# A change to a kernel

A Trainium2 kernel in raw Bass. Each change is traced through the code before it is run; then its result is given, and at the end why.

## The inputs

From the reference program:

~~~python
kernel_name = 'mk_prb_d4_jaxref_r8_578ae8'
~~~

The reference program's inputs, by name, type and shape:

~~~text
L0_attn_x: float32 [8, 512, 128]
L0_attn_Wq: float32 [128, 128]
L0_attn_bq: float32 [128]
L0_attn_Wk: float32 [128, 128]
L0_attn_bk: float32 [128]
L0_attn_Wv: float32 [128, 128]
L0_attn_bv: float32 [128]
L0_attn_temperature: float32 [16, 1, 1]
L0_ffn_w_gate: int32 [384, 128]
L0_ffn_w_up: int32 [384, 128]
L0_ffn_w_down: int32 [128, 384]
L1_attn_Wq: float32 [128, 128]
L1_attn_bq: float32 [128]
L1_attn_Wk: float32 [128, 128]
L1_attn_bk: float32 [128]
L1_attn_Wv: float32 [128, 128]
L1_attn_bv: float32 [128]
L1_attn_Wo: float32 [128, 128]
L1_attn_bo: float32 [128]
L1_ffn_r1_w: float32 [64, 134]
L1_ffn_r1_b: float32 [64]
L1_ffn_r2_w: float32 [32, 64]
L1_ffn_w_up: float32 [32, 512, 128]
L1_ffn_w_down: float32 [32, 128, 256]
L1_ffn_a_up: float32 [16, 256, 128]
L1_ffn_a_down: float32 [16, 128, 128]
L2_attn_Wq: float32 [128, 128]
L2_attn_Wk: float32 [128, 128]
L2_attn_Wv: float32 [128, 128]
L2_attn_Wm1: float32 [32, 128]
L2_attn_bm1: float32 [32]
L2_attn_Wm2: float32 [16, 32]
L2_attn_bm2: float32 [16]
L2_attn_Wproj: float32 [128, 128]
L2_attn_Wfc: float32 [512, 128]
L2_attn_Wcp: float32 [128, 512]
L2_ffn_w_g: float32 [8, 128]
L2_ffn_c_fc: float32 [8, 128, 512]
L2_ffn_c_proj: float32 [8, 512, 128]
L3_attn_Wq: float32 [128, 128]
L3_attn_Wk: float32 [128, 128]
L3_attn_Wv: float32 [128, 128]
L3_attn_Wb: float32 [128, 4]
L3_attn_conv_q_w: float32 [128, 4]
L3_attn_conv_k_w: float32 [128, 4]
L3_attn_conv_v_w: float32 [128, 4]
L3_attn_ms_w3: float32 [128, 3]
L3_attn_ms_w15: float32 [128, 15]
L3_attn_ms_w31: float32 [128, 31]
L3_attn_kernel_mix_w: float32 [96, 32]
L3_attn_channel_mixer_w: float32 [128, 128]
L3_attn_fusion_w1: float32 [140, 256]
L3_attn_fusion_b1: float32 [256]
L3_attn_fusion_w2: float32 [256, 12]
L3_attn_fusion_b2: float32 [12]
L3_attn_o_norm_w: float32 [32]
L3_attn_Wo: float32 [128, 128]
L3_ffn_v_first: float32 [4, 256, 128]
L3_ffn_capital_shares: float32 [3]
L3_ffn_ln1_w: float32 [128]
L3_ffn_ln1_b: float32 [128]
L3_ffn_ln2_w: float32 [128]
L3_ffn_ln2_b: float32 [128]
L3_ffn_Wr: float32 [128, 128]
L3_ffn_Wv: float32 [128, 128]
L3_ffn_Wo: float32 [128, 128]
L3_ffn_Ws: float32 [128, 128]
L3_ffn_K_rwkv: float32 [2, 128, 512]
L3_ffn_V_rwkv: float32 [2, 512, 128]
L3_ffn_conf_rwkv: float32 [2, 128]
L3_ffn_W1: float32 [128, 128]
L3_ffn_W2: float32 [128, 128]
L3_ffn_W3: float32 [128, 128]
L3_ffn_conf_trans: float32 [128]
L3_ffn_w_diff: float32 [128]
L3_ffn_W_aff: float32 [128, 3]
L3_ffn_W_bridge: float32 [128, 128]
~~~

## The kernel

This version passes the check below. Parts that the changes do not touch are left out, as marked.

~~~python
import itertools
from contextlib import ExitStack
import numpy as np
import concourse.bass as bass
from concourse import mybir
F32 = mybir.dt.float32
I32 = mybir.dt.int32
U32 = mybir.dt.uint32
BF16 = mybir.dt.bfloat16
F16 = mybir.dt.float16
ALU = mybir.AluOpType
ACT = mybir.ActivationFunctionType
# ... lines 13 to 15 left out
NTOK = NB * T
H0 = 16
HD = C // H0
EPS = 1e-5
class Core:
    def __init__(self, nc, ctx):
        self.nc, self.ctx, self.sems = nc, ctx, []
    def sb(self, name, shape, dt=F32):
        return self.ctx.enter_context(self.nc.sbuf_tensor(name, shape, dt))
    def ps(self, name, shape, dt=F32):
        return self.ctx.enter_context(self.nc.psum_tensor(name, shape, dt))
    def sem(self, name):
        self.sems.append(self.nc.alloc_semaphore(name))
        return self.sems[-1]
    def recycle_sems(self):
        self.nc.clear_and_free_semaphores(self.sems)
        self.nc.all_engine_barrier()
        self.sems = []
def pair_statistics(v, g, src, b):
    for n in range(b * R // 2, (b + 1) * R // 2):
        m = v.bn_stats(g.stats[:, n].rearrange("p s k -> p (s k)"),
                       src[:, b, 2 * n - b * R:2 * n - b * R + 2].rearrange("p s c -> p c s"))
    return m
def layer_norm(nc, g, tag, src, dst, dst_T, scale=1.0, bias=None, by_row=False, ahead=None):
    ctx = ExitStack()
    with ctx:
        k = Core(nc, ctx)
        stats = g.stats
        var, std, rstd = (k.sb(f"ln{tag}_{n}", [128, NB * R // 2, 2]) for n in ("var", "std", "rstd"))
        ps = k.ps(f"ln{tag}_ps", [128, 3, T])
        var_ready, std_ready, rstd_ready, xn_ready, last_ready, turned, copied = (g.sem(f"ln{tag}_{n}") for n in (
            "var_ready", "std_ready", "rstd_ready", "xn_ready", "last_ready", "turned", "copied"))
        def normalise(eng, b, r):
# ... lines 49 to 55 stand in the diff
                    ahead(sp)
            @block.vector
            def _(v):
                v.tensor_scalar(var[:], stats[:, :, :, 2:3].rearrange("p n s o -> p n (s o)"),
                                1.0 / C, EPS, ALU.mult, ALU.add).then_inc(var_ready, 1)
                v.wait_ge(std_ready, 1)
                v.reciprocal(rstd[:], std[:]).then_inc(rstd_ready, 1)
                v.drain()
                for b in range(NB):
                    for r in range(R - 1):
                        m = normalise(v, b, r)
                    m.then_inc(xn_ready, 1)
            @block.gpsimd
# ... lines 69 to 125 left out
def attention0(nc, g, w, ahead):
    ctx = ExitStack()
    with ctx:
# ... lines 129 to 138 left out
        FIRST = 2
        NSP = 2 * 3 * 16
        temp_bk = k.sb("a0_temp_bk", [128, C])
        parts_next = k.sb("a0_parts_next", [128, 3, 2 * T], BF16)
        c1 = ExitStack()
        with c1:
            k1 = Core(nc, c1)
            KV = k1.sb("a0_KV", [128, 2, 2 * T])
            rest = k1.sb("a0_rest", [128, 2, 2 * T])
            parts = [k1.sb("a0_parts", [128, 3, 2 * T], BF16), parts_next]
            ps = [k1.ps(f"a0_proj{i}", [128, 3, T]) for i in range(2)]
            S = {n: g.sem(f"a0p_{n}") for n in (
# ... lines 151 to 157 stand in the diff
                    sp.wait_ge(S["parts_ready"], 1)
                    spill_left(sp, rows_k[0], parts[0][:, :, 0:T], spilled)
                    spill_right(sp, rows_v[0], parts[0][:, :, T:2 * T], spilled)
                    sp.wait_ge(spilled, NSP)
                    load(sp, 0, 0)
                @block.tensor
                def _(pe):
                    pe.wait_ge(g.a0_loaded, 7 * 16)
                    for b in range(FIRST):
                        s = b % 2
                        xr = g.XT[:, b].rearrange("c (r p) -> c r p", r=R)
                        for n, W in enumerate((Wk, Wv)):
# ... lines 170 to 173 left out
                def _(v):
# ... lines 175 to 195 left out
                    for b in range(FIRST):
                        second(b)
                        if b + 1 < FIRST:
# ... lines 199 to 201 left out
                def _(a):
# ... lines 203 to 206 left out
                    first(0)
                    for b in range(FIRST):
                        s = b % 2
                        a.wait_ge(S["projected"], b + 1)
                        a.activation(QT[:, b], ps[s][:, 2].rearrange("c (r p) -> c r p", r=R), ACT.Identity,
                                     bias=bq[:]).then_inc(S["q_read"], 1)
                        a.wait_ge(S["second_rest"], b + 1)
                        a.copy(parts[b][:, 1], rest[:, s]).then_inc(S["second_cast"], 1)
                        if b + 1 < FIRST:
                            first(b + 1)
                @block.gpsimd
                def _(pool):
                    for b in range(FIRST):
                        pool.wait_ge(S["third_rest"], b + 1)
                        pool.tensor_copy(parts[b][:, 2], rest[:, b % 2]).then_inc(S["parts_ready"], 1)
        NU = H0 * R // 2
        NRD = NU // 4
        NE = 16
        QS = k.sb("a0_QS", [C, R, 4 * 128])
        E = k.sb("a0_E", [128, NE, 2, T])
        nmax, Z, rZ = (k.sb(f"a0_{n}", [128, 2, 2, 2, 2]) for n in ("nmax", "Z", "rZ"))
        ps_s = [k.ps(f"a0_scores{i}", [128, 2, T]) for i in range(3)]
        ps_turns = [k.ps(f"a0_turn{i}", [128, T]) for i in range(2)]
        KV, rest = k.sb("a0_KV_next", [128, 2 * T]), k.sb("a0_rest_next", [128, 2 * T])
        parts = parts_next
        S = {n: g.sem(f"a0_{n}") for n in (
            "scores_ready", "max_ready", "exp_ready", "scale_ready", "used", "added",
            "k_made", "k_read", "v_made", "kv_ready", "q_made", "q_read", "parts_ready", "spilled")}
        def unit(u):
            rd, n = divmod(u, 4)
            i, rr = divmod(rd, 2)
            r1, q = divmod(n, 2)
            return rd, i, 2 * rr + r1, r1, q
        def batches(body):
            for b in range(NB):
                body(b, b % 2, b > 0)
        def bank(b, u):
            return ps_s[(b * NU + u) % 3]
        def out_bank(b):
# ... lines 246 to 252 stand in the diff
                for b in range(1, NB):
                    n = b - FIRST + 1
                    if n > 0:
                        sp.wait_ge(S["parts_ready"], n)
                    spill_left(sp, rows_k[b], parts[:, :, 0:T], S["spilled"])
                    spill_right(sp, rows_v[b], parts[:, :, T:2 * T], S["spilled"])
                    sp.wait_ge(S["spilled"], b * NSP)
                    if n > 0:
                        sp.wait_ge(S["scores_ready"], (b - 1) * NU)
                    load(sp, b, b % 2)
            @block.gpsimd
            def _(pool):
                for b in range(FIRST, NB):
                    n = b - FIRST + 1
# ... lines 267 to 276 left out
                    pool.tensor_copy(parts[:, 2], rest[:]).then_inc(S["parts_ready"], 1)
            @block.vector
            def _(v):
# ... lines 280 to 299 left out
                def take_k(n):
                    ps_p = next_bank(n - 1)
                    v.wait_ge(S["k_made"], n)
                    if n > 1:
                        v.wait_ge(S["parts_ready"], n - 1)
# ... lines 305 to 315 left out
                def body(b, s, has_prev):
                    for u in range(NU):
# ... lines 318 to 324 left out
                        if u == 13 and b + FIRST < NB:
                            take_k(b + 1)
                        if u == 19 and b + FIRST < NB:
# ... lines 328 to 332 left out
            def _(a):
                def body(b, s, has_prev):
                    for u in range(NU):
                        rd, i, r, r1, q = unit(u)
                        if u == 25 and b + FIRST < NB:
                            a.wait_ge(S["q_made"], b + 1)
                            a.activation(QT[:, b + FIRST], next_bank(b)[:].rearrange("c (r p) -> c r p", r=R), ACT.Identity,
# ... lines 340 to 349 left out
            def _(pe):
# ... lines 351 to 376 left out
                def next_rows(b, u):
                    ps_p, x = next_bank(b), g.XT[:, b + FIRST]
# ... lines 379 to 400 left out
                def body(b, s, has_prev):
                    for u in range(NU):
                        scores(b, s, u, has_prev)
                        if u >= 8:
                            if u == 8 and has_prev:
                                if b - 1 + FIRST < NB:
# ... lines 407 to 412 left out
                        if b + FIRST < NB:
# ... lines 414 to 416 left out
                    for part in range(4):
                        outputs(NB - 1, 1, rd, part)
def ffn0(nc, g, w, ahead):
    NH = 3
    ctx = ExitStack()
    with ctx:
        k = Core(nc, ctx)
        wi = g.f0_weights
        wf = [k.sb(f"f0_wf{n}", [C, NH * 128]) for n in range(3)]
        sig = k.sb("f0_sig", [128, NH, T])
        Hd = k.sb("f0_H", [128, 2, NH, T])
        ps_g = k.ps("f0_g", [128, NH, T])
# ... lines 429 to 435 stand in the diff
            @block.vector
            def _(v):
                v.wait_ge(g.f0_loaded, 48)
                for n in range(3):
                    v.tensor_copy(wf[n][:], wi[n][:])
                v.drain()
                for n in range(3):
                    m = v.tensor_scalar(wf[n][:], wf[n][:], float(np.float32(1.0 / 127.0)), None, ALU.mult)
                m.then_inc(S["weights"], 1)
                def add(b):
                    v.wait_ge(S["out"], b + 1)
                    xb = g.X[:, b].rearrange("p r c -> p (r c)")
# ... lines 448 to 507 left out
    S = {n: g.sem(f"a1p_{n}") for n in ("projected", "evicted", "v_done", "v_read", "mixed", "rotated", "rested", "cast")}
# ... lines 509 to 610 left out
def attend1(nc, g, A, P, batches, move, ahead, Y, got, weight):
    SCALE = float(1.0 / np.sqrt(HD))
    KR = HD * TERMS
    max_rows, V1, nmax, maxT, max_rest, max_parts, OZ, rZ, rZw, S = (P[n] for n in (
        "max_rows", "V1", "nmax", "maxT", "max_rest", "max_parts", "OZ", "rZ", "rZw", "sems"))
# ... lines 616 to 621 left out
    with ctx:
# ... lines 623 to 644 left out
                if later(m, u)[0] < NMH:
                    next_slot("first", *later(m, u))
                if u == TURN:
                    next_slot("turn", m)
                if u == SPREAD and m:
                    next_slot("spread", m)
        next_slot("turn", NMH)
        next_slot("spread", NMH)
        next_slot("project", NMH)
        def slot_bank(n):
            return ps_f[n % 2]
        def unit(u):
# ... lines 657 to 663 stand in the diff
                    sp.wait_ge(S["max_split"], m + 1)
                    if m:
                        sp.wait_ge(S["max_moved"], m * 32)
                    sp.dma_start(max_rows.rearrange("n p s -> p n s"), max_parts[:]).then_inc(S["max_spilled"], 16)
                    sp.wait_ge(S["max_spilled"], m * 16 + 16)
                    for x in range(2):
                        sp.dma_start(Qh[64 * x + KR:64 * x + KR + 3, s, 4 * hf:4 * hf + 4],
                                     max_rows.rearrange("n (x p r) s -> x n p (r s)", x=2, r=R)[x]
                                     ).then_inc(S["max_moved"], 16)
                if opens:
                    max_to_rows(0, 0, 0)
                for b in batches:
# ... lines 676 to 998 left out
    v.drain()
    v.tensor_tensor(f, f, slot, ALU.add)
    v.drain()
    v.tensor_scalar(f, f, -1.0, None, ALU.add)
    v.drain()
    v.tensor_copy(idx_put, f)
    v.drain()
def turn_rows(nc, g, tag, src, dst, E, beside=None):
    ctx = ExitStack()
    with ctx:
        k = Core(nc, ctx)
        ps = [k.ps(f"{tag}_turned{i}", [E, T]) for i in range(3)]
# ... lines 1011 to 1017 stand in the diff
                    if b >= 3:
                        pe.wait_ge(read_v if b % 2 == 0 else read_a, (b - 3) // 2 + 1)
                    for r in range(R):
                        m = pe.transpose(ps[b % 3][:, r * 128:(r + 1) * 128], src[:, b, r], g.ident[:])
                    m.then_inc(turned, 1)
            @block.scalar
            def _(a):
                for b in range(0, NB, 2):
                    a.wait_ge(turned, b + 1)
                    out, in_ = spread(b)
                    a.copy(out, in_).then_inc(read_a, 1)
            @block.vector
# ... lines 1030 to 1038 left out
def route1(nc, g, w, tops, idx_put, idx_get, ahead, A, weights, weights_loaded, rows):
# ... lines 1040 to 1043 left out
    with ctx:
# ... lines 1045 to 1055 left out
        with c1:
            k1 = Core(nc, c1)
            r1a, r1b = k1.sb("f1_r1a", [C, 64]), k1.sb("f1_r1b", [6, 64])
            b1, r2 = k1.sb("f1_b1", [64, 1]), k1.sb("f1_r2", [64, NE])
            stats = k1.sb("f1_stats", [128, NT, 6])
            bst = k1.sb("f1_bst", [128, NT // 2, 2, 3])
            tmp = k1.sb("f1_tmp", [128, NT, C])
            stT = k1.sb("f1_stT", [6, 2, T])
            hT = k1.sb("f1_hT", [64, 2, T])
            ps_h = [k1.ps(f"f1_ps_h{i}", [64, T]) for i in range(2)]
            ps_t = [k1.ps(f"f1_ps_t{i}", [6, T]) for i in range(2)]
            ps_l = [k1.ps(f"f1_ps_l{i}", [128, R, NE]) for i in range(2)]
            S = {n: g.sem(f"f1_{n}") for n in ("loaded", "abs_ready", "sums", "roots", "stats_ready", "turned", "stT_ready",
# ... lines 1069 to 1075 stand in the diff
                        sp.dma_start(t[:], w[n]).then_inc(S["loaded"], 16)
                    ahead(sp)
                @block.vector
                def _(v):
                    def col(n, ts=slice(0, NT)):
                        return stats[:, ts, n:n + 1].rearrange("p t o -> p (t o)")
                    def moment(n):
                        return bst[:, :, :, n:n + 1].rearrange("p n s o -> p (n s o)")
                    for n in range(NT // 2):
                        v.bn_stats(bst[:, n].rearrange("p s k -> p (s k)"), xn[:, 2 * n:2 * n + 2].rearrange("p s c -> p c s"))
                    v.drain()
                    v.tensor_copy(col(0), moment(1))
                    v.tensor_tensor(q[:], moment(1), moment(1), ALU.mult)
# ... lines 1089 to 1160 left out
                        hidden(b)
                        if b:
                            logits(b - 1)
                    logits(NB - 1)
        SH = [128, NT, NE]
        J = projection1(nc, g, k, weights, weights_loaded, rows)
        product, evict, cast, mix, rotate, remain, add_v, spill, landed = (J[n] for n in (
            "product", "evict", "cast", "mix", "rotate", "remain", "add_v", "spill", "landed"))
        EARLY = 9
        c2 = ExitStack()
        with c2:
            k2 = Core(nc, c2)
# ... lines 1173 to 1179 stand in the diff
                    v.drain()
                    v.tensor_tensor(P[:], P[:], bc(q[:], SH), ALU.subtract).then_inc(sub, 1)
                    v.wait_ge(ex, 1)
                    v.tensor_reduce(sum4[:], P[:].rearrange("p t (n l) -> p t l n", l=4), AX.X, ALU.add)
                    v.drain()
                    v.tensor_reduce(sum2[:], sum4[:].rearrange("p t (m l) -> p t m l", l=2), AX.X, ALU.add)
                    v.drain()
                    v.tensor_reduce(q[:], sum2[:], AX.X, ALU.add)
                    v.drain()
                    v.reciprocal(tops[0][:], q[:])
                    v.wait_ge(weights_loaded, 4 * 16)
                    add_v(v, 0)
# ... lines 1192 to 1220 left out
        with c3:
# ... lines 1222 to 1231 left out
            turn_rows(nc, g, "f1_score", P[:].rearrange("p (b r) e -> p b r e", r=R), ST, NE, first_rotation)
            SQ, eqm = (k3.sb(f"f1_{n}", [128, LQ]) for n in ("SQ", "eqm"))
            pre, D = (room[:, 2 * n:2 * n + 2].rearrange("p b t -> p (b t)") for n in range(2))
            D_tok = room[:, 4:6].rearrange("p b t -> p (b t)").rearrange("p (b r e) -> p b r e", b=NB, r=R)
            fold, before = k3.sb("f1_fold", [128, 128]), k3.sb("f1_before", [128, 128])
            base = k3.sb("f1_base", [128, 1])
            fold_half, cnt_half = k3.sb("f1_fold_half", [128, 128], F16), k3.sb("f1_cnt_half", [128, 1], F16)
            cand = k3.sb("f1_cand", [128, 1], I32)
            cnt, need, off = (k3.sb(f"f1_{n}", [128, 1]) for n in ("cnt", "need", "off"))
            ps_c = k3.ps("f1_ps_c", [128, 4])
            ps_d = k3.ps("f1_ps_d", [128, 2, R, 128])
            small = ps_d[:, 0, 0].bitcast(I32)
# ... lines 1244 to 1250 stand in the diff
                        sp.dma_start(SQ[32 * p:32 * p + 32], ST[:, 2 * p:2 * p + 2].rearrange("e b t -> e (b t)")
                                     ).then_inc(S["spread"], 16)
                    for t, n in ((fold, "fold"), (before, "before"), (base, "L1_base")):
                        sp.dma_start(t[:], w[n]).then_inc(S["spread"], 16)
                    spill(sp, 0)
                    spill(sp, 1)
                    landed(sp, 0)
                    A["load"](sp, 0, 0, 0)
                    A["load"](sp, 0, 0, 1)
                    A["load_v"](sp, 0, 0)
                    spill(sp, 2)
                    landed(sp, 1)
# ... lines 1263 to 1397 left out
def experts1(nc, g, E, ye, stored):
    NE, CAP = 32, int(1.25 * NTOK / 32)
    HALF = CAP // 2
    NL = NL1
    ctx = ExitStack()
    with ctx:
        k = Core(nc, ctx)
        xe, rows_loaded = E["xe"], E["rows_loaded"]
        up, down, aup, adown = E["up"], E["down"], E["aup"], E["adown"]
        xT = k.sb("f1_xT", [C, 2, CAP])
        sg = k.sb("f1_sg", [128, 2, 3, CAP])
        hd = k.sb("f1_hd", [128, 2, 3, CAP])
        ps_x = k.ps("f1_ps_x", [C, 2, 512])
        ps_g = k.ps("f1_ps_g", [128, 2, 512])
# ... lines 1412 to 1418 stand in the diff
                for e in range(NL, NE):
                    sp.wait_ge(S["x_turned"], e - NL + 1)
                    sp.dma_start(xe[:, e % NL], rows[e]).then_inc(rows_loaded[e % NL], 16)
                    sp.wait_ge(S["gu_done"], e - NL + 1)
                    E["load_up"](sp, e)
                    sp.wait_ge(S["y_done"], e - NL + 1)
                    E["load_down"](sp, e)
                    if e % 2:
                        E["load_adapter"](sp, e // 2)
            @block.tensor
            def _(pe):
                def turn(e):
# ... lines 1431 to 1578 left out
def route2(nc, g, w, tops, idx_put, mix, consts, loaded, scatter_first):
# ... lines 1580 to 1584 left out
    with ctx:
# ... lines 1586 to 1589 left out
        eq, rest = k.sb("f2_eq", [128, NT, NE]), k.sb("f2_rest", [128, NT, NE])
        slot = k.sb("f2_slot", [128, 2, NT])
        q, gap = k.sb("f2_q", [128, NT]), k.sb("f2_gap", [128, NT])
        wg, rev, base, less = consts
        less16, same16, ones16 = (k.sb(f"f2_{n}", [128, 128], BF16) for n in ("less16", "same16", "ones16"))
        LT = k.sb("f2_LT", [128, QUADS, R, 128])
        hit16 = k.sb("f2_hit16", [128, NB, R, KE], BF16)
        sum16 = k.sb("f2_sum16", [128, NB, KE], BF16)
        valid, posn = k.sb("f2_valid", [128, NT, KE]), k.sb("f2_posn", [128, NT, KE])
        hid = k.sb("a2_hid", [32, 2, T])
        ps_h = [k.ps(f"a2_ps_h{i}", [32, T]) for i in range(2)]
        ps_x = [k.ps(f"a2_ps_x{i}", [C, T]) for i in range(4)]
        ps_p = k.ps("f2_ps_p", [128, NB, R, KE])
# ... lines 1603 to 1609 stand in the diff
                scatter_first(pool)
            @block.tensor
            def _(pe):
                def scores(s):
                    for j in range(4):
                        m = pe.matmul(ps_x[s][32 * j:32 * j + 32, :], wg[:], g.XT[:, 4 * s + j], start=True, stop=True)
                    m.then_inc(S["scores_done"], 1)
                def turn_scores(s):
                    pe.wait_ge(S["scores_read"], s + 1)
                    for r in range(R):
                        m = pe.transpose(ps_x[2 + s][:, r * 128:(r + 1) * 128], LT[:, s, r], g.ident[:])
                    m.then_inc(S["scores_turned"], 1)
# ... lines 1622 to 1746 left out
def experts_and_scan2(nc, g, w, mix, yT, first, bufs, weights_at, put, ahead, stored):
# ... lines 1748 to 1760 left out
    with ctx:
        k = Core(nc, ctx)
        selI, selJ, pick = mix["selI"], mix["selJ"], mix["pick"]
        xe = k.sb("f2_xe", [128, 2, 2, C + 1])
        row_at = k.sb("f2_row_at", [128, 4, 2], U32)
        xT = k.sb("f2_xT", [C, 2, TS])
        hr = k.sb("f2_hr", [128, 2, NF, TS])
        gk_e, kv = k.sb("a2m_gk_e", [128, 3, T]), k.sb("a2m_kv", [128, 2, T])
        NS = NT + 1
        state = k.sb("a2m_state", [128, NS, T])
        ps_k, ps_v, ps_d, ps_q = (k.ps(f"a2m_ps_{n}", [128, T]) for n in "kvdq")
        ps_x, ps_y = k.ps("f2_ps_x", [128, T]), k.ps("f2_ps_y", [128, T])
        ps_h = k.ps("f2_ps_h", [128, NF, TS])
        S = {n: g.sem(f"f2m_{n}") for n in ("x_turned", "xT_ready", "h_done", "r_ready", "h_ready", "y_done", "y_ready",
                                            "gated", "k_spread", "v_spread", "expanded", "k_read", "kv_done", "scanned",
# ... lines 1776 to 1782 stand in the diff
                    if t < TILES:
                        if t >= 2:
                            sp.wait_ge(S["x_turned"], t - 1)
                            sp.wait_ge(S["row_ready"], t - 1)
                        sp.dma_start(xe[:, t % 2].rearrange("p h c -> p (h c)"), in_rows[t]).then_inc(xl[t % 2], 16)
                def load_weights(t):
                    e = t // TE + 2
                    if t % TE == TE - 1 and e < NE:
                        sp.wait_ge(S["y_done"], t + 1)
                        sp.dma_start(up[:, e % 2], w["L2_ffn_c_fc"][e]).then_inc(wl[e % 2], 16)
                        sp.dma_start(down[:, e % 2], w["L2_proj"][e]).then_inc(wl[e % 2], 16)
                sp.wait_ge(put, 16 * 2 * NB * R)
# ... lines 1795 to 1974 left out
def scan2(nc, g, mix, yT, batches, beside, ahead):
# ... lines 1976 to 1978 left out
    START = batches.start
    tag = f"a2_{START}"
    ctx = ExitStack()
    with ctx:
        k = Core(nc, ctx)
        selI, selJ, pick = mix["selI"], mix["selJ"], mix["pick"]
        gk_e, kv = k.sb(f"{tag}_gk_e", [128, 3, T]), k.sb(f"{tag}_kv", [128, 2, T])
        state = k.sb(f"{tag}_state", [128, NT, T])
        ps_k = k.ps(f"{tag}_ps_k", [128, T])
        ps_v = [k.ps(f"{tag}_ps_v{i}", [128, T]) for i in range(2)]
        ps_d = [k.ps(f"{tag}_ps_d{i}", [128, T]) for i in range(2)]
        ps_q = [k.ps(f"{tag}_ps_q{i}", [128, T]) for i in range(2)]
# ... lines 1991 to 1997 stand in the diff
            @block.tensor
            def _(pe):
                def spread(ps, name, sel, i, turn):
                    b, t = START + i // NT, ORDER[i % NT]
                    rows = slice(32 * ((t // 2 + turn) % 4), 32 * ((t // 2 + turn) % 4) + 32)
                    return pe.matmul(ps[:], sel[rows, t % 2], mix[name][rows, b], start=True, stop=True)
                def spread_k(i):
                    if i >= ALL:
                        return
                    if i:
                        pe.wait_ge(S["k_read"], i)
                    spread(ps_k, "gk", selI, i, 3).then_inc(S["k_spread"], 1)
# ... lines 2010 to 2093 left out
def finish2(nc, g, weights, weights_loaded, yT, Y, got, stored, weight):
    NF = 4
    RMS_EPS = float(np.finfo(np.float32).eps)
    ctx = ExitStack()
    with ctx:
        k = Core(nc, ctx)
        Wp, Wfc, Wcp = weights
        ypT = k.sb("a2_ypT", [C, 2, T])
        sq = k.sb("a2_sq", [128, 2, R, C])
        ms, inv = k.sb("a2_ms", [128, 2, R]), k.sb("a2_inv", [128, 2, R])
        hr = k.sb("a2_hr", [128, 2, NF, T])
        ps_y = [k.ps(f"a2_ps_y{i}", [128, T]) for i in range(2)]
        ps_p = k.ps("a2_ps_p", [128, T])
        ps_f = [k.ps(f"a2_ps_f{i}", [128, T]) for i in range(3)]
# ... lines 2108 to 2114 stand in the diff
                    sp.wait_ge(s, 20 * 32)
                rows = g.outs2.rearrange("(n b p r) c -> n b p (r c)", n=2, b=NB, r=R)
                for b in range(NB):
                    for n in range(2):
                        sp.dma_start(Y[:, n, b * R:(b + 1) * R].rearrange("p r c -> p (r c)"), rows[n, b]
                                     ).then_inc(got[b], 16)
            @block.tensor
            def _(pe):
                def project(b):
                    if b >= 2:
                        pe.wait_ge(S["y_added"], b - 1)
                        pe.wait_ge(S["sq_ready"], b - 1)
                    for r in range(R):
# ... lines 2128 to 2296 left out
def ffn3(nc, g, w, out_rows):
# ... lines 2298 to 2300 left out
    with ctx:
# ... lines 2302 to 2310 left out
        with c1:
            k1 = Core(nc, c1)
            rows = k1.sb("f3_rows", [128, NB, R, C])
            km = Core(nc, ExitStack())
            W = km.sb("f3_W", [C, 5, C])
            def load_weights(sp):
                sp.wait_ge(g.ln_cols_loaded, 16)
                sp.dma_start(W[:], w["L3_mix"]).then_inc(mix_loaded, 16)
                for t, src in zip(weights, (w["L3_bidw"], w["L3_ffn_capital_shares"].unsqueeze(0).broadcast_to([128, 3]),
                                            w["rev32"][:, 29:32], w["L3_W13"], w["L3_K"], w["L3_V"])):
                    sp.dma_start(t[:], src).then_inc(weights_loaded, 16)
            layer_norm(nc, g, "3a", g.XN, rows, HT, scale=ln_cols[:, 0:1], bias=ln_cols[:, 1:2], by_row=True,
                       ahead=load_weights)
            Ws2 = km.sb("f3_Ws2", [C, C])
            rg, pr = km.sb("f3_rg", [C, 2, T]), km.sb("f3_pr", [C, 2, T])
# ... lines 2326 to 2332 stand in the diff
                        x, i = HT[:, b], b % 2
                        if b >= 2:
                            pe.wait_ge(S["p_ready"], b - 1)
                            pe.wait_ge(S["sg_ready"], b - 1)
                        pe.matmul(ps_r[i][:], W[:, 0], x, start=True, stop=True).then_inc(S["r_done"], 1)
                        pe.matmul(ps_v[i][:], W[:, 1], x, start=True, stop=True).then_inc(S["v_done"], 1)
                        pe.matmul(ps_s[i][:], Ws2[:], x, start=True, stop=True).then_inc(S["s_done"], 1)
                    def outputs(b):
                        pe.wait_ge(S["p_ready"], b + 1)
                        if b >= 2:
                            pe.wait_ge(S["o_read"], b - 1)
                        for r in range(R):
# ... lines 2345 to 2392 left out
def experts3(nc, g, weights, weights_loaded, SG, HT, out_rows):
# ... lines 2394 to 2396 left out
    with ctx:
        k = Core(nc, ctx)
        bidw, cap, rev, W, K, V = weights
        conf = k.sb("f3_conf", [128, R, 4])
        bid = k.sb("f3_bid", [128, R, 3])
        wt = k.sb("f3_wt", [128, 2, R, 3])
        top = k.sb("f3_top", [128, R])
        hr = k.sb("f3_hr", [128, 2, NH, T])
        yT = k.sb("f3_yT", [C, 2, T])
        ps_b = k.ps("f3_ps_b", [128, R, 7])
        ps_h = [k.ps(f"f3_ps_h{i}", [128, T]) for i in range(3)]
        ps_y = [k.ps(f"f3_ps_y{i}", [C, T]) for i in range(2)]
        ps_t = [k.ps(f"f3_ps_t{i}", [128, T]) for i in range(2)]
# ... lines 2410 to 2416 stand in the diff
                for b in range(NB):
                    sp.wait_ge(S["added"], 3 * b + 3)
                    sp.dma_start(out_rows[:, b], g.X[:, b].rearrange("p r c -> p (r c)")).then_inc(stored, 16)
                sp.wait_ge(stored, NB * 16)
            @block.tensor
            def _(pe):
                def bids(b):
                    if b:
                        pe.wait_ge(S["bids_read"], b)
                    for r in range(R):
                        m = pe.matmul(ps_b[:, r], HT[:, b, r * 128:(r + 1) * 128], bidw[:],
                                      start=True, stop=True)
# ... lines 2429 to 2607 left out
def chunk_inputs3(nc, g, consts, consts_loaded, VT, G, MK2, spill, mats):
    NC3 = T // 32
    ctx = ExitStack()
    with ctx:
# ... lines 2612 to 2617 left out
        beta, kb, vb = (k.sb(f"a3_{n}", [C, T]) for n in ("beta", "kb", "vb"))
        nrm, rs = k.sb("a3_nrm", [64, T]), k.sb("a3_rs", [64, T])
        ka, vk = k.sb("a3_ka", [C, 2, 2, T]), k.sb("a3_vk", [C, 2, 2, T])
        A = k.sb("a3_A", [128, 2, T])
        ps_p = [k.ps(f"a3_ps_p{i}", [C, T]) for i in range(3)]
        ps_b = k.ps("a3_ps_b", [C, T])
        ps_n = k.ps("a3_ps_n", [C, 2, T])
        ps_a, ps_l = k.ps("a3_ps_a", [128, T]), k.ps("a3_ps_l", [128, T])
        S = {n: g.sem(f"a3a_{n}") for n in (
            "mk_done", "mk_read", "we_ready", "proj_done", "beta_done", "beta_ready", "sig_ready", "y_ready", "sq_ready",
            "sums_done", "roots_ready", "rs_ready", "spread_done", "normed", "kb_ready", "hc_ready", "a_done", "l_done",
            "a_masked", "l_masked")}
# ... lines 2630 to 2636 stand in the diff
                    s = b % 2
                    sp.wait_ge(S["a_masked"], b + 1)
                    sp.wait_ge(S["l_masked"], b + 1)
                    sp.dma_start(spill["ka"][b], ka[:, s].rearrange("p a t -> p (a t)")).then_inc(spilled[s], 16)
                    for h in range(4):
                        sp.dma_start(mats[b, h].rearrange("n c e -> c n e"),
                                     A[32 * h:32 * h + 32, s].rearrange("c (n e) -> c n e", e=32)
                                     ).then_inc(spilled[s], 16)
                for b in range(NB):
                    s = b % 2
                    if b:
                        spill_chunks(b - 1)
# ... lines 2649 to 2816 left out
def recurrence3(nc, g, w, VT, G, taps, MS, MK2, OT, spill, mats, invs):
# ... lines 2818 to 2822 left out
    with ctx:
# ... lines 2824 to 2840 left out
        with c1:
# ... lines 2842 to 2847 left out
            S = {n: g.sem(f"a3c_{n}") for n in ("mats_loaded", "inverted", "solved", "eye_loaded", "u_done", "u_read", "w_done",
                                                "w_read", "o_read", "tapped", "ms_done", "ms_read", "mix_done", "mix_read")}
            stored = [g.sem(f"a3c_stored{t}") for t in range(NG)]
            q_loaded = [g.sem(f"a3c_q_loaded{b}") for b in range(NB)]
            inv_loaded = [g.sem(f"a3c_inv_loaded{i}") for i in range(RING3)]
            loaded = [g.sem(f"a3c_loaded{i}") for i in range(RING3)]
            conv = [(b, s) for b in range(NB) for s in range(MIXED3)]
            AHEAD, PER = 78, 3
            conv_of = [conv[AHEAD + PER * i:AHEAD + PER * (i + 1)] for i in range(NHB)]
            late = [(s, b) for j in range(0, NB, 2) for s in range(MIXED3 + 1, MS3) for b in (j, j + 1)]
            LEAD = 24
            late_of = [late[LEAD + 6 * i:LEAD + 6 * (i + 1)] for i in range(NHB)]
# ... lines 2860 to 2866 stand in the diff
                        s = b % RING3
                        sp.wait_ge(stored[b // 2], 16)
                        for h in range(4):
                            sp.dma_start(invT[32 * h:32 * h + 32, s], invs[b, h].rearrange("n e c -> e n c")
                                         ).then_inc(inv_loaded[s], 16)
                    def load_q(b):
                        sp.dma_start(AQ[:, b, 1].rearrange("p n c -> p (n c)"), spill["q"][b]).then_inc(q_loaded[b], 16)
                    for t in range(NG):
                        sp.dma_start(M[:, t].rearrange("p c e -> p (c e)"),
                                     mats.rearrange("(t b) h n c e -> t (b h n) (c e)", b=2)[t]).then_inc(S["mats_loaded"], 16)
                    sp.dma_start(eye[:], w["L3_eye32"]).then_inc(S["eye_loaded"], 16)
                    for b in range(RING3):
# ... lines 2879 to 3010 left out
                        v.tensor_tensor(AQ[:, b, 1, ns], AQ[:, b, 1, ns], ps_w[p][:, :, 32:64], ALU.subtract
                                        ).then_inc(S["w_read"], 1)
                        if i - 1 in mixed:
                            c = mixed[i - 1]
                            v.wait_ge(S["mix_done"], c + 1)
                            v.wait_ge(S["ms_read"], c + 1)
                            v.tensor_tensor(MS[:, c], MS[:, c], ps_c[:], ALU.add).then_inc(S["mix_read"], 1)
                        if p:
                            pair_statistics(v, g, g.XN, b)
        ps_s = [k.ps(f"a3_ps_s{i}", [128, 2, 8, 64]) for i in range(2)]
        ps_c = [k.ps(f"a3_ps_d{i}", [C, T]) for i in range(2)]
        S = {n: g.sem(f"a3s_{n}") for n in ("out_read", "conv_done")}
# ... lines 3023 to 3029 stand in the diff
                    pe.wait_ge(state_ready[f], n)
                    if f == 0 and n >= 3:
                        pe.wait_ge(S["out_read"], n - 2)
                    for b in range(4 * f, 4 * f + 4):
                        for h in range(4):
                            hs = slice(32 * h, 32 * h + 32)
                            m = pe.matmul(ps_s[n % 2][hs, f, b % 4], St[hs, n % 2, b], AQ[hs, b, :, n], start=True, stop=True)
                    m.then_inc(moved[f], 1)
                for n in range(1, NC3):
                    move(n, 0)
                    move(n, 1)
                    if n in LATE:
# ... lines 3042 to 3069 left out
def fusion3(nc, g, w, VT, MS, OT):
    NH = 4 * R
    ctx = ExitStack()
    with ctx:
# ... lines 3074 to 3089 left out
        ps_h = k.ps("a3f_ps_h", [128, 2, T])
        ps_l = k.ps("a3f_ps_l", [128, NH, 3])
        ps_o, ps_y = k.ps("a3f_ps_o", [C, T]), k.ps("a3f_ps_y", [128, T])
        S = {n: g.sem(f"a3d_{n}") for n in (
            "loaded", "wo_ready", "turned", "br_ready", "F_ready", "F_turned", "FT_ready", "h_done", "h_ready", "l_done",
            "l_read", "diff_ready", "exp_ready", "o_ready", "sq_ready", "ss_ready", "root_ready", "on_ready", "o_turned", "oT_ready",
            "y_done", "y_read")}
        NLD = 7 * 16
        def heads(x):
            return x.rearrange("p (m d) -> p m d", d=32)
        def by_row(x):
            return x.rearrange("c (p r) -> c r p", r=R)
        def in_time(x):
# ... lines 3103 to 3109 stand in the diff
                               (b2, w["L3_attn_fusion_b2"].unsqueeze(0).broadcast_to([128, 12])), (nw, w["L3_nw"]),
                               (Wo, w["L3_attn_Wo"])):
                    sp.dma_start(t[:], src).then_inc(S["loaded"], 16)
            @block.tensor
            def _(pe):
                def turn(b, n):
                    i = 3 * b + n
                    if i >= 2:
                        pe.wait_ge(S["br_ready"], i - 1)
                    x = (MS[:, b], OT[:, b], VT[:, b, PAD3:PAD3 + T])[n]
                    for r in range(R):
                        m = pe.transpose(ps_t[i % 2][:, r * 128:(r + 1) * 128], by_row(x)[:, r], g.ident[:])
                    m.then_inc(S["turned"], 1)
# ... lines 3123 to 3319 left out
def build(nc, w, out):
    ctx = ExitStack()
    with ctx:
# ... lines 3323 to 3337 left out
        until_l2 = ctx.enter_context(ExitStack())
        first = Core(nc, until_l2)
        g.a0_weights = [first.sb(f"a0_w{n}", [C, C]) for n in "qkv"] + [
            first.sb("a0_bkv", [128, 2, C]), first.sb("a0_bq", [C, 1]), first.sb("a0_temp", [128, 1])]
        g.a0_loaded = nc.alloc_semaphore("a0_loaded")
        g.f0_weights = [first.sb(f"f0_wi{n}", [C, 3 * 128], I32) for n in range(3)]
        g.f0_loaded = nc.alloc_semaphore("f0_loaded")
        g.ln_cols_loaded = nc.alloc_semaphore("ln_cols_loaded")
        until_l1 = ctx.enter_context(ExitStack())
        fills = Core(nc, until_l1)
        zeros = fills.sb("zeros", [128, 1280])
        empty = fills.sb("empty", [128, 10, C + 1])
# ... lines 3350 to 3356 stand in the diff
                v.memset(empty[:, :, 0:C], 0.0)
                v.memset(empty[:, :, C:C + 1], NO_TOKEN)
                for b in range(NB):
                    v.wait_ge(x_loaded[b // 2], 16)
                    pair_statistics(v, g, g.X, b)
            @block.sync
            def _(sp):
                for i in range(4):
                    bs = slice(2 * i, 2 * i + 2)
                    sp.dma_start(g.X[:, bs].rearrange("p b r c -> p b (r c)"),
                                 w["L0_attn_x"][bs].rearrange(x_rows, r=R)).then_inc(x_loaded[i], 16)
                sp.dma_start(g.ident[:], w["identity"]).then_inc(loaded, 16)
# ... lines 3369 to 3518 left out
~~~

## The check

Each version is built for the chip and then run in the instruction-level simulator with its race detector on. The run must end, and the outputs must be finite and agree with the reference within bounds. A version can fail by a data race, a semaphore race, a deadlock, NaN or inf, wrong values, a read of memory that it has not written, or a refusal by the build. The simulator fills memory that was never written with NaN and refuses most reads of bytes that still belong to an earlier tile.

## Change 1, to the kernel above

~~~diff
--- before.py
+++ after.py
@@ -49,7 +49,7 @@
             n, s = divmod(b * R + r, 2)
             return eng.tensor_scalar(dst[:, b, r], src[:, b, r], stats[:, n, s, 1:2], rstd[:, n, s:s + 1],
                                      ALU.subtract, ALU.mult)
-        with nc.Block() as block:
+        with nc.Block(no_gpsimd_drain=True) as block:
             if ahead is not None:
                 @block.sync
                 def _(sp):
@@ -151,7 +151,7 @@
                 "projected", "kv_read", "q_read", "kv_ready", "first_cast", "second_rest", "second_cast", "third_rest",
                 "parts_ready")}
             spilled = g.sem("a0p_spilled")
-            with nc.Block() as block:
+            with nc.Block(no_gpsimd_drain=True) as block:
                 @block.sync
                 def _(sp):
                     ahead(sp)
@@ -246,7 +246,7 @@
             return ps_turns[b % 2]
         def next_bank(b):
             return ps_turns[(b + 1) % 2]
-        with nc.Block() as block:
+        with nc.Block(no_gpsimd_drain=True) as block:
             @block.sync
             def _(sp):
                 sp.wait_ge(rows_sem[0], 64)
@@ -429,7 +429,7 @@
         ps_u = k.ps("f0_u", [128, NH, T])
         ps_o = [k.ps(f"f0_o{i}", [128, T]) for i in range(2)]
         S = {n: g.sem(f"f0_{n}") for n in ("weights", "gu", "sig", "h", "out", "added")}
-        with nc.Block() as block:
+        with nc.Block(no_gpsimd_drain=True) as block:
             @block.sync
             def _(sp):
                 ahead(sp)
@@ -657,7 +657,7 @@
             i, r2 = divmod(u, 8)
             r, q = divmod(r2, 2)
             return i, r, q
-        with nc.Block() as block:
+        with nc.Block(no_gpsimd_drain=True) as block:
             @block.sync
             def _(sp):
                 def max_to_rows(m, s, hf):
@@ -1011,7 +1011,7 @@
         turned, read_a, read_v = (g.sem(f"{tag}_{n}") for n in ("turned", "read_a", "read_v"))
         def spread(b):
             return (dst[:, b].rearrange("e (p r) -> e p r", r=R), ps[b % 3][:].rearrange("e (r p) -> e p r", r=R))
-        with nc.Block() as block:
+        with nc.Block(no_gpsimd_drain=True) as block:
             @block.tensor
             def _(pe):
                 for b in range(NB):
@@ -1069,7 +1069,7 @@
                                                "h_done", "h_ready", "logits", "logits_read")}
             NG = 4
             GT = NT // NG
-            with nc.Block() as block:
+            with nc.Block(no_gpsimd_drain=True) as block:
                 @block.sync
                 def _(sp):
                     for t, n in ((r1a, "L1_r1a"), (r1b, "L1_r1b"), (b1, "L1_b1"), (r2, "L1_r2"), (rev, "rev32")):
@@ -1173,7 +1173,7 @@
             eq, rest = k2.sb("f1_eq", SH), k2.sb("f1_rest", SH)
             sum4, sum2 = k2.sb("f1_sum4", [128, NT, 4]), k2.sb("f1_sum2", [128, NT, 2])
             sub, ex = g.sem("f1_sub"), g.sem("f1_ex")
-            with nc.Block() as block:
+            with nc.Block(no_gpsimd_drain=True) as block:
                 @block.vector
                 def _(v):
                     v.tensor_reduce(q[:], P[:], AX.X, ALU.max)
@@ -1244,7 +1244,7 @@
             bits, clear = small[:, 0:31], small[:, 32:33]
             S = {n: g.sem(f"f1_{n}") for n in ("spread", "count_ready", "folded", "tail_ready", "tail_folded", "D_ready",
                                                "D_turned")}
-            with nc.Block() as block:
+            with nc.Block(no_gpsimd_drain=True) as block:
                 @block.sync
                 def _(sp):
                     for p in range(NQ):
@@ -1412,7 +1412,7 @@
         ps_u = k.ps("f1_ps_u", [128, 2, 512])
         ps_y = k.ps("f1_ps_y", [128, 2, 512])
         S = {n: g.sem(f"f1e_{n}") for n in ("x_turned", "xT_ready", "gu_done", "sg_ready", "h_ready", "y_done", "y_ready")}
-        with nc.Block() as block:
+        with nc.Block(no_gpsimd_drain=True) as block:
             @block.sync
             def _(sp):
                 rows = g.slots1.rearrange("(e p two) c -> e p two c", p=HALF, two=2)
@@ -1603,7 +1603,7 @@
         S = {n: g.sem(f"f2_{n}") for n in ("scores_done", "scores_read", "scores_turned", "logits_ready",
                                            "hits_ready", "counted", "put_ready", "gap_ready", "exp_ready", "nbm2_ready",
                                            "hid_done", "hid_ready", "made", "taken")}
-        with nc.Block() as block:
+        with nc.Block(no_gpsimd_drain=True) as block:
             @block.gpsimd
             def _(pool):
                 pool.wait_ge(S["put_ready"], 1)
@@ -1776,7 +1776,7 @@
                                             "state_ready", "picked", "sum_read", "q_spread", "row_ready")}
         xl = [g.sem(f"f2m_x_loaded{i}") for i in range(2)]
         in_rows = g.slots2.rearrange("(n p two) c -> n p (two c)", p=128, two=2)
-        with nc.Block() as block:
+        with nc.Block(no_gpsimd_drain=True) as block:
             @block.sync
             def _(sp):
                 def load(t):
@@ -1991,7 +1991,7 @@
         ps_y = k.ps(f"{tag}_ps_y", [128, T])
         S = {n: g.sem(f"{tag}_{n}") for n in ("k_spread", "v_spread", "expanded", "k_read", "kv_done", "scanned", "state_ready", "picked",
                                            "y_read")}
-        with nc.Block() as block:
+        with nc.Block(no_gpsimd_drain=True) as block:
             @block.sync
             def _(sp):
                 ahead(sp)
@@ -2108,7 +2108,7 @@
         ps_m = [k.ps(f"a2_ps_m{i}", [128, T]) for i in range(2)]
         S = {n: g.sem(f"a2m_{n}") for n in ("y_done", "p_done", "p_read", "sq_ready", "y_added", "f_done",
                                             "f_read", "h_ready", "m_steps", "m_done", "m_added")}
-        with nc.Block() as block:
+        with nc.Block(no_gpsimd_drain=True) as block:
             @block.sync
             def _(sp):
                 for s in stored:
@@ -2326,7 +2326,7 @@
             ps_r, ps_v, ps_s, ps_o = ([km.ps(f"f3_ps_{n}{i}", [128, T]) for i in range(2)] for n in "rvso")
             S = {n: g.sem(f"f3_{n}") for n in ("w_done", "w_ready", "r_done", "v_done", "s_done", "r_ready",
                                                "sg_ready", "p_ready", "o_done", "o_read")}
-            with nc.Block() as block:
+            with nc.Block(no_gpsimd_drain=True) as block:
                 @block.tensor
                 def _(pe):
                     def inputs(b):
@@ -2410,7 +2410,7 @@
         S = {n: g.sem(f"f3e_{n}") for n in ("bids_done", "conf_ready", "bids_read", "h_done", "g_ready", "relu_ready", "h_ready",
                                             "y_done", "yT_ready", "turned", "added")}
         stored = g.sem("f3e_stored")
-        with nc.Block() as block:
+        with nc.Block(no_gpsimd_drain=True) as block:
             @block.sync
             def _(sp):
                 sp.wait_ge(g.slots_zeroed, 16 * 20)
@@ -2630,7 +2630,7 @@
         spilled = [g.sem(f"a3a_spilled{i}") for i in range(2)]
         NSP = 7 * 16
         NLD = 9 * 16
-        with nc.Block() as block:
+        with nc.Block(no_gpsimd_drain=True) as block:
             @block.sync
             def _(sp):
                 def spill_chunks(b):
@@ -2860,7 +2860,7 @@
             mixed = {5 * j + 2 + n: 2 * j + n for j in range(NB // 2 - 1) for n in range(2)}
             def conv_bank(b):
                 return ps_m[(b + 1) % 2 if b < 6 else 0]
-            with nc.Block() as block:
+            with nc.Block(no_gpsimd_drain=True) as block:
                 @block.sync
                 def _(sp):
                     def load_inverses(b):
@@ -3023,7 +3023,7 @@
         moved = [g.sem(f"a3s_moved{i}") for i in range(2)]
         state_ready = [g.sem(f"a3s_state_ready{i}") for i in range(2)]
         LATE = {4: NB - 2, 6: NB - 1}
-        with nc.Block() as block:
+        with nc.Block(no_gpsimd_drain=True) as block:
             @block.tensor
             def _(pe):
                 def move(n, f):
@@ -3103,7 +3103,7 @@
             return x.rearrange("c (r p) -> c p r", r=R)
         def turns(i):
             return [b if 0 <= b < NB else None for b in (i + 2, i + 1, i, i - 1, i - 2, i - 3)]
-        with nc.Block() as block:
+        with nc.Block(no_gpsimd_drain=True) as block:
             @block.sync
             def _(sp):
                 for t, src in ((W1x, w["L3_W1x"]), (W1f, w["L3_W1f"]), (b1, w["L3_b1"]), (W2, w["L3_W2"]),
@@ -3350,7 +3350,7 @@
         loaded = g.sem("loaded")
         x_loaded = [g.sem(f"x_loaded{i}") for i in range(4)]
         x_rows = "b (p r) c -> p b (r c)"
-        with nc.Block() as block:
+        with nc.Block(no_gpsimd_drain=True) as block:
             @block.vector
             def _(v):
                 v.memset(zeros[:], 0.0).then_inc(zeroed, 1)
~~~

### Trace

**Step 1. The hunks, in order.** Every hunk replaces `nc.Block()` with `nc.Block(no_gpsimd_drain=True)`. No tile, bank, index, shape, wait or increment changes.
- 49: `layer_norm`, which has a Pool body.
- 151: first block of `attention0`, with a Pool body writing `parts[b][:, 2]`.
- 246: second block of `attention0`, with a Pool body writing `parts[:, 2]`.
- 429: `ffn0`.
- 657: `attend1`, where SP moves the row maxima.
- 1011: `turn_rows`, with PE and ACT bodies printed.
- 1069, 1173, 1244: the three blocks of `route1`.
- 1412: `experts1`.
- 1603: `route2`, where Pool waits on `put_ready` and calls `scatter_first(pool)`.
- 1776: `experts_and_scan2`.
- 1991: `scan2`.
- 2108: `finish2`.
- 2326: the block in `ffn3`.
- 2410: `experts3`.
- 2630: `chunk_inputs3`.
- 2860, 3023: the two blocks of `recurrence3`.
- 3103: `fusion3`.
- 3350: first block of `build`, with DVE and SP bodies printed.

**Step 2. What can change.** The flag concerns only what Pool does at the end of a block. Work of PE, ACT, DVE and SP keeps its block end. The candidates are Pool instructions still running when a block closes, Pool-issued DMAs, and semaphores cleared later. No instruction is added in front of a wait, so no new wait cycle arises from the printed lines. SBUF and PSUM totals do not move.

**Step 3. First block of `attention0`, by hand.** Pool runs `pool.wait_ge(S["third_rest"], b + 1)` and then `pool.tensor_copy(parts[b][:, 2], rest[:, b % 2]).then_inc(S["parts_ready"], 1)`.
- b=0: wait for 1, write `a0_parts` part 2 from `rest[:, 0]`, `parts_ready` becomes 1. SP has `sp.wait_ge(S["parts_ready"], 1)` before it spills `parts[0]`. This pair is closed by its own semaphore.
- b=1: wait for 2, write `parts_next[:, 2]` from `rest[:, 1]`, `parts_ready` becomes 2. No printed line waits for 2. The middle of the DVE body, lines 175 to 195, is left out.

**Step 4. Who reads `parts_next[:, 2]`?** In the second block `parts = parts_next`, and SP loops from b=1. There n = 1 - 2 + 1 = 0, so `if n > 0` skips the `parts_ready` wait. `spill_left(sp, rows_k[1], parts[:, :, 0:T], ...)` reads all three parts, including the one written by Pool. `sp.wait_ge(rows_sem[0], 64)` counts row loads for batch 0, and concerns other bytes. At b=2, n=1, and SP waits for `parts_ready` 1 of the new semaphore. At b=NB-1 it waits for NB-2, matching Pool's NB-FIRST copies. Only the b=1 read therefore rests on the boundary between the two blocks.

**Step 5. A second access on that boundary.** `KV`, `rest` and `parts[0]` live in `c1`, which closes after the first block. Later tiles such as `QS` and `E` may take their place. Pool's last read is `rest[:, 1]`. Its completion would also have to precede a writer of the reused bytes. The same boundary decides both.

**Step 6. Does the boundary still order Pool?** A semaphore increment on a sequencer-only instruction such as a nop, with no wait or drain before it, is not a completion signal; the Trainium skill's PSUM page says that such an increment can fire while the engine works, and that a standalone barrier belongs on a drain. If the block's closing barrier were of the bare kind for Pool, step 4 would be a data race. The all-engine barrier used for loop back edges is described as a leader/follower drain and wait across the five engines. A barrier of that form contains Pool's own drain, and the flag would then remove an additional one. The printed lines do not show the block's exit, so this remains the open risk rather than a proven fault.

**Step 7. Distance in time.** Pool's b=1 copy covers 2T columns of one part. Between it and the SP read stand the end of the block and the meeting of engines. Time alone is no ordering, so this lowers nothing in a race detector.

**Step 8. Second block of `attention0`.** Pool's copy for each b from 2 to NB-1 raises `parts_ready`. SP waits for n at each of those b before reading. The final count NB-2 is waited for, so Pool's last copy finishes before SP's last spill. DVE's `if n > 1: v.wait_ge(S["parts_ready"], n - 1)` guards rewriting of the scratch. This block is ordered without its end.

**Step 9. `layer_norm`.** DVE normalises r from 0 to R-2 and Pool's body is left out, as is the consumer of `last_ready`. That name indicates a completion count for the last row, but its waiter cannot be checked. The small `rstd` tile is freed on exit, so Pool's final read matters there too.

**Step 10. Pool DMAs.** `route2` starts its scatter through `scatter_first(pool)`. `experts_and_scan2` has `sp.wait_ge(put, 16 * 2 * NB * R)` before the loads it guards. The data of all 2·NB·R scatters is counted at 16 each, and that full count is what shows landing. `slots_zeroed` gets `sp.wait_ge(g.slots_zeroed, 16 * 20)` in `experts3`. In `finish2`, SP waits for `20 * 32` on each `stored` semaphore before reading rows into `Y`. These closures do not use the block end.

**Step 11. Semaphore clearing.** `recycle_sems` clears the list and then calls `nc.all_engine_barrier()`. A clear must follow the last increments. The second increment of `a0p_parts_ready` has no printed wait. Pool's DMA counts in step 10 have full waits.

**Step 12. Blocks with no Pool body printed.** `turn_rows` exchanges work among PE, ACT and DVE. `build` zero-fills on DVE and loads on SP. The flag changes no order between those engines. Pool bodies in left-out parts of other blocks cannot be judged.

**Step 13. Weighing.** The riskiest access is SP's b=1 spill of `parts_next[:, :, 0:T]` after Pool's b=1 `tensor_copy`, because no semaphore wait is printed for it. What would close it is the engine meeting at the block's end, provided it drains Pool as the all-engine barrier is described to do. Pool's DMA traffic has explicit full counts. A pass is the likelier forecast; a data race at that spill is the main alternative.

Verdict before the run: it passes the check (chance of passing: 64 in 100).

### Result

The version failed with a data race.

~~~text
RaceCondition: Single-core race (core 0)
READ(a0_parts_next) without proper synchronization with prior op WRITE(a0_parts_next) which is Pool instruction #15, but this READ is only synchronized with Pool instructions through #14. The current op is SDMA packets on HWDGE queue of SP (qSPDynamicHW) engines 0,1,2,3,4,5,6,7,8,9,10,11,12,13,14,15 (#40 on engine 0).
Prior Instruction I-377 :  PL TensorCopy wait:S[a0p_third_rest]>=2 out=[dt.bfloat16@a0_parts_next_set+2048:[[3072, 128], [1, 1024]]] in=[dt.float32@a0_rest_set+1024:[[2048, 128], [1, 1024]]]  update:S[a0p_parts_ready]++1
Current Instruction I-403 :  SP DMACopy out=[dt.bfloat16@a0_rows_k_set+395776:[[3072, 128], [1, 512]]] in=[dt.bfloat16@a0_parts_next_set+2048:[[3072, 128], [1, 512]]] queue=qSPDynamicHW mode=Copy oob_is_err=True cce_op=AluOpType.bypass single_packet=False ant_dge_precooked=True  update:S[a0_spilled]+=16
~~~

## Trying a fix

Step 4 found this fault: I-403 is SP's b=1 spill of `a0_parts_next`, I-377 Pool's copy raising `a0p_parts_ready` to 2, Pool instruction #15. Change 1's hunk at 151 removed the ordering. SP must wait for 2 inside that block, which also covers steps 5 and 11.

~~~diff
--- before.py
+++ after.py
@@ -161,4 +161,5 @@
                     sp.wait_ge(spilled, NSP)
                     load(sp, 0, 0)
+                    sp.wait_ge(S["parts_ready"], FIRST)
                 @block.tensor
                 def _(pe):
~~~

Pool raises `parts_ready` once for each of b=0 and b=1, so the count 2 is reached and orders SP after both copies. The block's closing meeting then passes that order on to users of the freed `rest` and to the clearing. SP has already issued everything the printed lines of this block need, so a deadlock is unlikely. The main risk is a second race hidden by this one, at a left-out Pool body in a later block. Chance of passing: 77 in 100.

The patched version passed the check.

The run confirms the cause: with SP held for Pool's second copy, the race is gone and none appears behind it; the patched version was not run on a chip. It cures the fault and keeps all of change 1's hunks, though no run tested one alone. SP's arrival at this block's end can no longer overlap that copy. A wait for `FIRST` at the end of this block's Pool body is another place to mend.

## Why change 1 failed

The message's rule decides the case: SP was ordered only behind Pool instructions before the last copy. With `no_gpsimd_drain=True`, leaving the block did not order SP behind that copy's completion; before the change, the Pool drain at the block's end did.

A chip would be exposed too if the meeting that remains at the block's exit, which is not printed, does not wait for Pool's engine work. The Trainium skill's PSUM page says a sequencer-only increment can fire while engine work is in flight, and its GPSIMD page ties completion to a wait on the instruction's semaphore. SP could then spill stale bytes. Not run.

The trace in hindsight. Step 6 went wrong. It reasoned that "A barrier of that form contains Pool's own drain, and the flag would then remove an additional one." That carried a description of loop back edges over to a block's exit without support. The flag's own name says which drain goes, and the skill passage cited in that step says what a bare semaphore meeting fails to prove.

Steps 3 and 4 had already found the unguarded read. Step 13 then named the exact access but closed it with the assumed drain.

Step 11 rightly noted that the second increment has no printed wait. Step 5's second risk, Pool's late read of `rest[:, 1]`, was not named by the message. In the patched version SP's wait inside the block covers both, since the copy must have completed before SP reaches the block's end; for the other engines this rests on their meeting SP at that end, whose code is not printed.

To carry over. When a drain of Pool is removed from a block's end, take each Pool instruction that may still be running there and find what waits for its completion, such as a semaphore wait or another drain, before anything later reads or overwrites what it wrote, overwrites what it read, or clears its semaphore. Guards such as `if n > 0` that skip the first trip of the next block deserve the count by hand.
